# A change to a kernel

A Trainium2 kernel in raw Bass. Each change is traced through the code before it is run; then its result is given, and at the end why.

## The inputs

From the reference program:

~~~python
kernel_name = 'mk_adj_preln_d2_adj_r2_410171'
_drawn_inputs = setup_inputs
def setup_inputs(seed: int=0):
    np.random.seed(seed)
    _w = jnp.asarray
    def _rec_inputs():
        import jax
        import jax.numpy as jnp
        _gk = jax.random.key(seed)
        x = -0.0003929 + 0.9999 * jax.random.normal(jax.random.fold_in(_gk, 1), (8, 1024, 256), jnp.float32)
        _a = jax.random.bernoulli(jax.random.fold_in(_gk, 2), 0.00195312, (8, 1024, 1024))
        _a = jnp.logical_or(_a, jnp.swapaxes(_a, -1, -2))
        _a = jnp.logical_or(_a, jnp.eye(1024, dtype=bool))
        _af = _a.astype(jnp.float32)
        _af = _af * jax.random.uniform(jax.random.fold_in(_gk, 3), (8, 1024, 1024), jnp.float32, 0.05, 1)
        adj = _af
        return (x, adj)
    x, adj = _rec_inputs()
    def _L0_gnn_setup():
        import jax, jax.numpy as jnp
        import numpy as np
        B, N, C_IN, C_OUT = (8, 2048, 256, 256)
        key = jax.random.key(seed)
        k1, k2, k3, k4 = jax.random.split(key, 4)
        node_features = jax.random.normal(k1, (B, N, C_IN), dtype=jnp.float32)
        adj_matrix = jax.random.uniform(k2, (B, N, N), dtype=jnp.float32)
        W = jax.random.normal(k3, (C_IN, C_OUT), dtype=jnp.float32) / np.sqrt(C_IN)
        b = jax.random.normal(k4, (C_OUT,), dtype=jnp.float32) * 0.01
        return {'node_features': node_features, 'adj_matrix': adj_matrix, 'W': W, 'b': b}
    _L0_gnn_all = _L0_gnn_setup()
    _L0_gnn_in = {k: v for k, v in _L0_gnn_all.items() if k in ('W', 'b')}
    del _L0_gnn_all
    def _L1_gnn_setup():
        import jax, jax.numpy as jnp
        import numpy as np
        B, N, D = (8, 1024, 256)
        key = jax.random.key(seed)
        ks = jax.random.split(key, 8)
        scale = 0.5 / np.sqrt(D)
        x = jax.random.normal(ks[0], (B, N, D), dtype=jnp.float32)
        adj = jax.random.uniform(ks[1], (B, N, N), dtype=jnp.float32)
        Wq_w = jax.random.normal(ks[2], (D, D), dtype=jnp.float32) * scale
        Wk_w = jax.random.normal(ks[3], (D, D), dtype=jnp.float32) * scale
        Wv_w = jax.random.normal(ks[4], (D, D), dtype=jnp.float32) * scale
        Wq_b = jnp.zeros((D,), dtype=jnp.float32)
        Wk_b = jnp.zeros((D,), dtype=jnp.float32)
        Wv_b = jnp.zeros((D,), dtype=jnp.float32)
        return {'x': x, 'adj': adj, 'Wq_w': Wq_w, 'Wq_b': Wq_b, 'Wk_w': Wk_w, 'Wk_b': Wk_b, 'Wv_w': Wv_w, 'Wv_b': Wv_b}
    _L1_gnn_all = _L1_gnn_setup()
    _L1_gnn_in = {k: v for k, v in _L1_gnn_all.items() if k in ('Wq_w', 'Wq_b', 'Wk_w', 'Wk_b', 'Wv_w', 'Wv_b')}
    del _L1_gnn_all
    return {'x': x, 'adj': adj, 'L0_gnn_W': _L0_gnn_in['W'], 'L0_gnn_b': _L0_gnn_in['b'], 'L1_gnn_Wq_w': _L1_gnn_in['Wq_w'], 'L1_gnn_Wq_b': _L1_gnn_in['Wq_b'], 'L1_gnn_Wk_w': _L1_gnn_in['Wk_w'], 'L1_gnn_Wk_b': _L1_gnn_in['Wk_b'], 'L1_gnn_Wv_w': _L1_gnn_in['Wv_w'], 'L1_gnn_Wv_b': _L1_gnn_in['Wv_b']}
def setup_inputs(seed=0):
    import zlib
    import numpy as np
    out = dict(_drawn_inputs(seed))
    spreads = {'L1_gnn_Wq_b': (0.0, 0.1), 'L1_gnn_Wk_b': (0.0, 0.8), 'L1_gnn_Wv_b': (0.0, 0.1)}
    factors = {'L0_gnn_b': 6.888}
    for name, (base, spread) in spreads.items():
        noise = np.random.default_rng([zlib.crc32(name.encode()), seed]).standard_normal(out[name].shape)
        drawn = base * np.exp(spread * noise) if base else spread * noise
        out[name] = jnp.asarray(drawn.astype(out[name].dtype))
    for name, factor in factors.items():
        out[name] = (out[name] * factor).astype(out[name].dtype)
    return out
~~~

## The kernel

This version passes the check below. Parts that the changes do not touch are left out, as marked.

~~~python
import concourse.bass as bass
from concourse import mybir
from contextlib import ExitStack
F32 = mybir.dt.float32
F32R = mybir.dt.float32r
ALU = mybir.AluOpType
ACT = mybir.ActivationFunctionType
P = 128
EPS = 1e-5
AHEAD, LEAD = 4, 2
RING = 16 + AHEAD
HALVES = 6
SIDE = {(6, 1): ("y", 1, 0), (6, 3): ("y", 1, 1), (8, 1): ("h", 1, 0), (8, 3): ("h", 1, 1),
        (9, 3): ("v", 1, 0), (10, 3): ("v", 1, 1), (11, 2): ("z", 1, 0), (12, 1): ("z", 1, 1),
        (12, 3): ("v", 1, 2), (13, 2): ("v", 1, 3), (14, 1): ("y", 1, 2), (14, 3): ("y", 1, 3),
        (0, 1): ("h", 0, 2), (0, 3): ("h", 0, 3), (1, 3): ("z", 0, 2), (2, 2): ("z", 0, 3),
        (3, 1): ("v", 0, 4), (4, 1): ("v", 0, 5), (4, 3): ("v", 0, 6), (5, 2): ("v", 0, 7)}
FIRST = {(0, 1): None, (0, 3): None, (1, 1): ("h", 0, 2), (1, 3): ("h", 0, 3), (2, 2): ("z", 0, 2),
         (3, 1): ("z", 0, 3), (3, 3): ("v", 0, 4)}
LAST = {(1, 3): None, (2, 2): ("z", 0, 2), (3, 1): ("z", 0, 3), (3, 3): ("v", 0, 4)}
SUMS = {1: [(1, 1)], 3: [(1, 2)], 4: [(1, 3)], 6: [(1, 4), (1, 5)], 8: [(1, 6)], 9: [(1, 7)], 14: [(2, 0)]}
H0 = {11: (2, 2), 12: (2, 3), 14: (2, 4), 0: (1, 5), 2: (1, 6), 3: (1, 7)}
H0_AHEAD = {10: (2, 0), 11: (2, 1)}
XB = {11: (2, 0), 13: (2, 1), 1: (1, 2), 5: (1, 3)}
X1B = {8: (1, 0), 9: (1, 1), 0: (0, 2), 2: (0, 3)}
STATS = {3: (0, 2), 4: (2, 4), 8: (4, 6), 10: (6, 8)}
def build(nc, x, adj, w0, b0, wq, bq, wk, bk, wv, bv, out):
    B, N, C = x.shape
    CH = C // P
    Q = 512
    NC = N // Q
    KT = N // P
    QT = Q // P
    TILES = NC * KT
    VW = C + 2
    assert (CH, NC, KT, QT, TILES) == (2, 2, 8, 4, 16)
    G, R, W = 4, 32, Q // 4
# ... lines 38 to 41 left out
    LOAD = 16 * G
    with ExitStack() as ctx:
        def sb(name, shape, dt=F32):
            return ctx.enter_context(nc.sbuf_tensor(name, shape, dt))
        def ps(name, shape):
            return ctx.enter_context(nc.psum_tensor(name, shape, F32))
        def sem(name):
            return ctx.enter_context(nc.semaphore(name))
        rows = sb("rows", [P, 2, G * QT, W])
        nat = sb("nat", [P, 2, N])
        a_t = sb("a_t", [P, RING, Q])
        hi = sb("hi", [P, 4, Q], F32R)
        lo = sb("lo", [P, 4, Q], F32R)
# ... lines 55 to 75 left out
        nm0 = sb("nm0", [P, NC, QT])
        rstd0 = sb("rstd0", [P, NC, QT])
        nmr0 = sb("nmr0", [P, NC, QT])
        st1 = sb("st1", [P, 2, 6])
        mv1 = sb("mv1", [P, 2, 2, 2])
        ve1 = sb("ve1", [P, 2, 2])
        nm1 = sb("nm1", [P, 2, 2])
        rstd1 = sb("rstd1", [P, 2, 2])
        nmr1 = sb("nmr1", [P, 2, 2])
        pad = sb("pad", [P, 1])
        ident = sb("ident", [P, P])
        ones = sb("ones", [P, P])
        ones_r = sb("ones_r", [P, P], F32R)
        sums = sb("sums", [P, Q])
        mhalf = sb("mhalf", [P, QT])
        w_hi = sb("w_hi", [P, CH, C], F32R)
        w_lo = sb("w_lo", [P, CH, C], F32R)
        m_hi = sb("m_hi", [P, CH, C], F32R)
        m_lo = sb("m_lo", [P, CH, C], F32R)
        wv_hi = sb("wv_hi", [P, CH, VW], F32R)
        wv_lo = sb("wv_lo", [P, CH, VW], F32R)
        b0_all = sb("b0_all", [P, C])
        bv_all = sb("bv_all", [P, C])
        bqk = sb("bqk", [P, 2, CH])
        bprod = sb("bprod", [P, CH])
        bz = sb("bz", [P, CH])
# ... lines 102 to 105 left out
        wv_f = xs[:, 22:24, :]
        bank_t = ps("bank_t", [P, Q])
        bank_s = ps("bank_s", [P, Q])
        agg = ps("agg", [P, CH, Q])
        att = ps("att", [P, QT, Q])
        rows_in = [sem(f"rows_in{h}") for h in range(2)]
        nat_in = [sem(f"nat_in{u}") for u in range(2)]
        x_got = [sem(f"x_got{c}") for c in range(NC)]
        weights_in = sem("weights_in")
        biases_in = sem("biases_in")
        stored = sem("stored")
        ident_zero = sem("ident_zero")
        ident_ready = sem("ident_ready")
        ones_ready = sem("ones_ready")
        sums_done = sem("sums_done")
        sums_ready = sem("sums_ready")
        sums_turned = sem("sums_turned")
        bprod_ready = sem("bprod_ready")
        setup_pe = sem("setup_pe")
        setup_dve = sem("setup_dve")
        w_ready = sem("w_ready")
        weights_ready = sem("weights_ready")
        ah_done = sem("ah_done")
        y_done = sem("y_done")
        ht_done = sem("ht_done")
        z_done = sem("z_done")
        v_done = sem("v_done")
        s_done = sem("s_done")
        pv_done = sem("pv_done")
# ... lines 135 to 150 left out
        rinv0_ready = sem("rinv0_ready")
# ... lines 152 to 158 left out
        bn0 = sem("bn0")
# ... lines 160 to 172 left out
        def nth(per, batch, n, by=1):
            return max((batch * per + n + 1) * by, 0)
        def x_tile(a, r):
            return (2 * a + r // QT) % HALVES * QT + r % QT
        def side_at(b, t, pos):
            own = FIRST if b == 0 else LAST if b == B - 1 else {}
            place = own[(t, pos)] if (t, pos) in own else SIDE.get((t, pos))
            if place is None:
                return None
            kind, later, n = place
            return (kind, b + later, n) if b + later < B else None
        def weight_buf(b, t):
            return t % 4 if b == B - 1 else t % 2
        def adj_buf(n):
            return n % 4 if n < TILES else 2 + n % 2
        def score_bank(b, t):
            return (bank_s[:, :], agg[:, 0], agg[:, 1])[t % 3] if b == B - 1 else bank_s[:, :]
        def side_bank(kind, n, x):
            if n > 0 or x >= (2 if kind in ("h", "z") else QT):
                return bank_t[:, :]
            return {"y": (bank_s[:, :], bank_t[:, :], att[:, 0], att[:, 1]),
                    "h": (bank_s[:, :], bank_t[:, :]),
                    "z": (att[:, 0], att[:, 1]),
                    "v": (att[:, 2], att[:, 3], bank_s[:, :], bank_t[:, :])}[kind][x]
        block = ctx.enter_context(nc.Block())
        @block.sync
        def _(sp):
            def load_rows(chunk):
                a, c, h = chunk // 4, chunk // 2 % 2, chunk % 2
                if chunk > 1:
                    sp.wait_ge(a_t_ready, 4 * (chunk - 1))
                for g in (0, 2, 1, 3):
                    sp.dma_start(rows[R * g:R * g + R, h], adj_v[a, c, h, g]).then_inc(rows_in[h], 16)
            def load_nat(a, k):
                unit = KT * a + k - QT
                if unit > 1:
                    sp.wait_ge(rsum_ready, unit - 1)
                for g in (0, 2, 1, 3):
                    sp.dma_start(nat[R * g:R * g + R, unit % 2],
                                 nat_v[a, k // QT, k % QT, g]).then_inc(nat_in[unit % 2], 16)
            def load_x(a, c):
                s = x_tile(a, QT * c)
                if 2 * a + c >= HALVES:
                    sp.wait_ge(stored, (2 * a + c - HALVES + 1) * LOAD)
                elif a == 2:
                    sp.wait_ge(setup_pe, 1)
                    sp.wait_ge(w_ready, 1)
                for g in (0, 2, 1, 3):
                    sp.dma_start(xs[R * g:R * g + R, s:s + QT], x_v[a, c, g]).then_inc(x_got[c], 16)
            def store(a, c):
                s = x_tile(a, QT * c)
                sp.wait_ge(out_ready, nth(NC, a, c, QT))
                for g in (0, 2, 1, 3):
                    sp.dma_start(out_v[a, c, g], xs[R * g:R * g + R, s:s + QT]).then_inc(stored, 16)
            for g in range(2):
                sp.dma_start(xs[R * g:R * g + R, 0:QT], x_v[0, 0, g]).then_inc(x_got[0], 16)
            for g in range(2):
                sp.dma_start(rows[R * g:R * g + R, 0], adj_v[0, 0, 0, g]).then_inc(rows_in[0], 16)
            for g in range(2):
                sp.dma_start(xs[R * g:R * g + R, QT:2 * QT], x_v[0, 1, g]).then_inc(x_got[1], 16)
            for g in range(2):
                sp.dma_start(rows[R * g:R * g + R, 1], adj_v[0, 0, 1, g]).then_inc(rows_in[1], 16)
            sp.dma_start(b0_all[:, :], b0.rearrange("(a d) -> a d", a=1)
                         .to_broadcast([P, C])).then_inc(biases_in, 16)
            sp.dma_start(bv_all[:, :], bv.rearrange("(a d) -> a d", a=1)
                         .to_broadcast([P, C])).then_inc(biases_in, 16)
            with nc.allow_non_contiguous_dma(reason="two vectors of 256 down the partitions"):
                sp.dma_start(bqk[:, 0], bq.rearrange("(t p) -> p t", p=P)).then_inc(biases_in, 16)
                sp.dma_start(bqk[:, 1], bk.rearrange("(t p) -> p t", p=P)).then_inc(biases_in, 16)
            for dst, src in ((w_f, w0), (wq_f, wq), (wk_f, wk), (wv_f, wv)):
                sp.dma_start(dst, src.rearrange("(t p) d -> p t d", p=P)).then_inc(weights_in, 16)
            load_rows(2)
            load_rows(3)
            load_nat(0, 4)
            load_nat(0, 5)
            load_x(1, 0)
            load_rows(4)
            load_x(1, 1)
            load_nat(0, 6)
            load_nat(0, 7)
            load_rows(5)
            load_nat(1, 0)
            load_nat(1, 1)
            load_rows(6)
            load_nat(1, 2)
            for b in range(B):
                for t in range(TILES):
                    if t % 4 == 3 and 4 * b + t // 4 + 7 < 4 * B:
                        load_rows(4 * b + t // 4 + 7)
                    if t == 0 and b + 2 < B:
                        load_x(b + 2, 0)
# ... lines 264 to 273 left out
            s = x_tile(B - 1, QT)
            for part in range(2):
                sp.wait_ge(out_ready, nth(NC, B - 1, 0, QT) + 2 * part + 2)
                for g in range(2):
                    sp.dma_start(out_v[B - 1, 1, g][:, 2 * part:2 * part + 2],
                                 xs[R * g:R * g + R, s + 2 * part:s + 2 * part + 2]).then_inc(stored, 16)
            sp.wait_ge(stored, nth(NC, B - 1, 0, LOAD) + 2 * LOAD)
        @block.gpsimd
        def _(pool):
            def rstd_x(a, c):
                pool.wait_ge(st0_ready, nth(NC, a, c))
                pool.wait_ge(h0_hi_ready, nth(KT, a - 1, QT * c + QT - 1))
                pool.tensor_tensor(rstd0[:, c], ve0[:, c], mhalf[:, 0:QT], ALU.pow).then_inc(pow0, 1)
                pool.wait_ge(pow0, nth(NC, a, c))
                pool.tensor_tensor(nmr0[:, c], nm0[:, c], rstd0[:, c], ALU.mult).then_inc(ln0_ready, 1)
            def rstd_x1(a, n):
                pool.wait_ge(st1_ready, nth(4, a, n))
                pool.tensor_tensor(rstd1[:, n % 2], ve1[:, n % 2], mhalf[:, 0:2],
                                   ALU.pow).then_inc(pow1, 1)
                pool.wait_ge(pow1, nth(4, a, n))
                pool.tensor_tensor(nmr1[:, n % 2], nm1[:, n % 2], rstd1[:, n % 2],
                                   ALU.mult).then_inc(ln1_ready, 1)
            def adj_lo(n):
                pool.wait_ge(a_hi_ready, n + 1)
                pool.tensor_tensor(lo[:, adj_buf(n)], a_t[:, n % RING], hi[:, adj_buf(n)],
                                   ALU.subtract).then_inc(a_lo_ready, 1)
            def add_b0(a, pair):
                s = x_tile(a, 2 * pair)
                pool.wait_ge(biases_in, 4 * 16)
                pool.wait_ge(h0_ready, nth(KT, a, 2 * pair + 1))
                pool.tensor_tensor(xs[:, s:s + 2], xs[:, s:s + 2],
                                   b0_all[:, None, :].to_broadcast([P, 2, C]),
                                   ALU.add).then_inc(xb_ready, 1)
            def add_bv(a, pair):
                s = x_tile(a, 2 * pair)
                pool.wait_ge(h1_ready, nth(KT, a, 2 * pair + 1))
                pool.tensor_tensor(xs[:, s:s + 2], xs[:, s:s + 2],
                                   bv_all[:, None, :].to_broadcast([P, 2, C]),
                                   ALU.add).then_inc(x1b_ready, 1)
            pool.memset(ident[:, :], 0.0).then_inc(ident_zero, 1)
            pool.memset(mhalf[:, :], -0.5)
            pool.wait_ge(ident_zero, 1)
            pool.affine_select(out=ident[:, :], in_=ident[:, :], compare_op=ALU.not_equal,
                               fill=1.0, base=0, pattern=[[-1, P]],
                               channel_multiplier=1).then_inc(ident_ready, 1)
            pool.wait_ge(ident_ready, 1)
            rstd_x(0, 0)
            adj_lo(0)
# ... lines 322 to 371 left out
        def _(act):
            def h0_relu(a, r):
                c, s = r // QT, x_tile(a, r)
                act.wait_ge(ln0_ready, nth(NC, a, c))
                act.wait_ge(h0_ready, nth(KT, a, r - 2))
                act.activation(hf[:, r % 2], xs[:, s], ACT.Relu,
                               bias=nmr0[:, c, r % QT:r % QT + 1],
                               scale=rstd0[:, c, r % QT:r % QT + 1]).then_inc(hf_ready, 1)
                act.wait_ge(ah_done, nth(TILES, a - 1, KT + r))
                act.activation(h0_hi[:, r], xs[:, s], ACT.Relu,
                               bias=nmr0[:, c, r % QT:r % QT + 1],
                               scale=rstd0[:, c, r % QT:r % QT + 1]).then_inc(h0_hi_ready, 1)
            def row_sums(a, k):
                unit = KT * a + k - QT
                act.wait_ge(nat_in[unit % 2], (unit // 2 + 1) * LOAD)
                act.wait_ge(rinv0_ready, nth(NC, a - 1, k // QT))
                act.activation(nat[:, unit % 2], nat[:, unit % 2], ACT.Copy,
                               accum_out=rsum[:, k:k + 1]).then_inc(rsum_ready, 1)
            def adj_hi(n):
                act.wait_ge(a_t_ready, n + 1)
                act.wait_ge(ah_done, max(n - 3, 0) if n < TILES else n - 1)
                act.activation(hi[:, adj_buf(n)], a_t[:, n % RING], ACT.Copy).then_inc(a_hi_ready, 1)
            def g_split(a, c):
                act.wait_ge(ah_done, nth(TILES, a, KT * c + KT - 1))
                for k in range(CH):
                    act.activation(g_hi[:, k], agg[:, k], ACT.Copy).then_inc(g_hi_ready, 1)
            def h1_relu(a, n):
                act.wait_ge(ln1_ready, nth(4, a, n))
                if n % 2 == 0:
                    act.wait_ge(ht_done, nth(4, a, n - 1))
                for k in range(2):
                    act.activation(h1[:, 2 * (n % 2) + k], xs[:, x_tile(a, 2 * n + k)], ACT.Relu,
                                   bias=nmr1[:, n % 2, k:k + 1],
                                   scale=rstd1[:, n % 2, k:k + 1]).then_inc(h1_ready, 1)
            def side_hi(side):
                if side is None or side[0] == "y":
                    return
                kind, a, n = side
                bank = side_bank(*side)
                cols = slice(Q * (n // 2), Q * (n // 2) + Q)
                if kind == "h":
                    act.wait_ge(ht_done, nth(4, a, n))
                    act.activation(ht_hi[:, n % 2, cols], bank, ACT.Copy).then_inc(ht_hi_ready, 1)
                elif kind == "z":
                    act.wait_ge(z_done, nth(4, a, n))
                    act.activation(z_hi[:, n % 2, cols], bank, ACT.Identity,
                                   bias=bz[:, n % 2:n % 2 + 1]).then_inc(z_hi_ready, 1)
                else:
                    act.wait_ge(v_done, nth(KT, a, n))
                    act.activation(v_hi[:, n, 0:C], bank[:, 0:C], ACT.Copy).then_inc(v_hi_ready, 1)
            for g in range(2, G):
                act.dma_start(xs[R * g:R * g + R, 0:QT], x_v[0, 0, g]).then_inc(x_got[0], 16)
            for g in range(2, G):
                act.dma_start(rows[R * g:R * g + R, 0], adj_v[0, 0, 0, g]).then_inc(rows_in[0], 16)
            for g in range(2, G):
                act.dma_start(xs[R * g:R * g + R, QT:2 * QT], x_v[0, 1, g]).then_inc(x_got[1], 16)
            for g in range(2, G):
                act.dma_start(rows[R * g:R * g + R, 1], adj_v[0, 0, 1, g]).then_inc(rows_in[1], 16)
            for n in range(KT):
                h0_relu(0, n)
                adj_hi(n)
            adj_hi(8)
            adj_hi(9)
            adj_hi(10)
            g_split(0, 0)
            act.wait_ge(sums_done, 1)
            act.activation(sums[:, :], bank_s[:, :], ACT.Copy).then_inc(sums_ready, 1)
            adj_hi(11)
            row_sums(0, 4)
            row_sums(0, 5)
            adj_hi(12)
            h1_relu(0, 0)
            adj_hi(13)
            h1_relu(0, 1)
            adj_hi(14)
            side_hi(("h", 0, 0))
            side_hi(("h", 0, 1))
            adj_hi(15)
            row_sums(0, 6)
            row_sums(0, 7)
            h0_relu(1, 0)
            side_hi(("z", 0, 0))
            side_hi(("z", 0, 1))
            adj_hi(16)
            h0_relu(1, 1)
            g_split(0, 1)
            side_hi(("v", 0, 0))
            side_hi(("v", 0, 1))
            adj_hi(17)
            side_hi(("v", 0, 2))
            side_hi(("v", 0, 3))
            h0_relu(1, 2)
            h0_relu(1, 3)
            h0_relu(1, 4)
            adj_hi(18)
            h1_relu(0, 2)
            adj_hi(19)
            for b in range(B):
                for t in range(TILES):
# ... lines 471 to 486 left out
                    act.wait_ge(p_ready, nth(TILES, b, t))
                    act.activation(hi[:, w], pf[:, t % 2], ACT.Copy).then_inc(p_hi_ready, 1)
                    n = TILES * (b + 1) + t + AHEAD
                    if n < TILES * B:
# ... lines 491 to 502 left out
            for part in range(2):
                act.wait_ge(out_ready, nth(NC, B - 1, 0, QT) + 2 * part + 2)
                for g in range(2, G):
                    act.dma_start(out_v[B - 1, 1, g][:, 2 * part:2 * part + 2],
                                  xs[R * g:R * g + R, s + 2 * part:s + 2 * part + 2]).then_inc(stored, 16)
        @block.vector
        def _(dve):
            def h0_split(a, r):
                dve.wait_ge(hf_ready, nth(KT, a, r))
                dve.wait_ge(h0_hi_ready, nth(KT, a, r))
                dve.tensor_tensor(h0_lo[:, r], hf[:, r % 2], h0_hi[:, r],
                                  ALU.subtract).then_inc(h0_ready, 1)
            def stats_x(a, r0, r1):
                dve.wait_ge(x_got[r0 // QT], nth(1, a, 0, LOAD))
                for r in range(r0, r1):
                    dve.bn_stats(st0[:, r % QT], xs[:, x_tile(a, r)]).then_inc(bn0, 1)
                if r1 % QT:
                    return
                c = r0 // QT
                dve.wait_ge(bn0, nth(KT, a, r1 - 1))
                dve.memset(pad[:, :], 0.0)
                for r in range(QT):
                    dve.bn_aggr(mv0[:, c, r], st0[:, r]).then_inc(mv0_ready, 1)
                dve.wait_ge(ln0_ready, nth(NC, a - 1, c))
                dve.wait_ge(mv0_ready, nth(KT, a, QT * c + QT - 1))
                dve.tensor_scalar(ve0[:, c], mv0[:, c, :, 1], EPS, None, ALU.add)
                dve.tensor_scalar(nm0[:, c], mv0[:, c, :, 0], -1.0, None, ALU.mult).then_inc(st0_ready, 1)
            def transpose_tile(n):
                if n % QT == 0:
                    dve.wait_ge(rows_in[n // QT % 2], (n // QT // 2 + 1) * LOAD)
                cols = slice(R * (n % QT), R * (n % QT) + R)
                dve.transpose(a_t[:, n % RING].rearrange("p (k q r) -> p k q r", k=QT, q=G),
                              rows[:, n // QT % 2, :, cols].rearrange("p (q k) r -> p k q r", q=G),
                              ).then_inc(a_t_ready, 1)
            def g_rest(a, c):
                for k in range(CH):
                    dve.wait_ge(g_hi_ready, nth(4, a, 2 * c + k))
                    dve.tensor_tensor(g_lo[:, k], agg[:, k], g_hi[:, k],
                                      ALU.subtract).then_inc(g_lo_ready, 1)
            def invert_sums(a, c):
                if a > 0 or c > 0:
                    dve.wait_ge(rsum_ready, nth(KT, a, QT * c + QT - 1 - QT))
                    dve.reciprocal(rinv0[:, :], rsum[:, QT * c:QT * c + QT]).then_inc(rinv0_ready, 1)
                else:
                    dve.wait_ge(sums_turned, 1)
                    dve.reciprocal(rinv0[:, :], bank_t[:, 0:QT]).then_inc(rinv0_ready, 1)
            def layer0_end(a, n):
                bank = side_bank("y", a, n)
                dve.wait_ge(y_done, nth(4, a, n))
                dve.wait_ge(rinv0_ready, nth(NC, a, n // 2))
                dve.wait_ge(xb_ready, nth(4, a, n))
                for k in range(2):
                    r = 2 * n + k
                    s = x_tile(a, r)
                    ins = dve.scalar_tensor_tensor(xs[:, s], bank[:, C * k:C * k + C],
                                                   rinv0[:, r % QT:r % QT + 1], xs[:, s],
                                                   ALU.mult, ALU.add)
                ins.then_inc(x1_ready, 1)
                dve.wait_ge(x1_ready, nth(4, a, n))
                for k in range(2):
                    dve.bn_stats(st1[:, k], xs[:, x_tile(a, 2 * n + k)]).then_inc(bn1, 1)
                dve.wait_ge(bn1, nth(KT, a, 2 * n + 1))
                dve.memset(pad[:, :], 0.0)
                for k in range(2):
                    dve.bn_aggr(mv1[:, n % 2, k], st1[:, k]).then_inc(mv1_ready, 1)
                dve.wait_ge(mv1_ready, nth(KT, a, 2 * n + 1))
                dve.tensor_scalar(ve1[:, n % 2], mv1[:, n % 2, :, 1], EPS, None, ALU.add)
                dve.tensor_scalar(nm1[:, n % 2], mv1[:, n % 2, :, 0], -1.0, None,
                                  ALU.mult).then_inc(st1_ready, 1)
            def side_lo(side):
                if side is None:
                    return
                kind, a, n = side
                bank = side_bank(*side)
                cols = slice(Q * (n // 2), Q * (n // 2) + Q)
                if kind == "y":
                    layer0_end(a, n)
                elif kind == "h":
                    dve.wait_ge(ht_hi_ready, nth(4, a, n))
                    dve.tensor_tensor(ht_lo[:, n % 2, cols], bank, ht_hi[:, n % 2, cols],
                                      ALU.subtract).then_inc(ht_lo_ready, 1)
                elif kind == "z":
                    dve.wait_ge(z_hi_ready, nth(4, a, n))
                    dve.scalar_tensor_tensor(z_lo[:, n % 2, cols], bank, bz[:, n % 2:n % 2 + 1],
                                             z_hi[:, n % 2, cols], ALU.add,
                                             ALU.subtract).then_inc(z_lo_ready, 1)
                else:
                    dve.wait_ge(v_hi_ready, nth(KT, a, n))
                    dve.tensor_scalar(gk[:, n:n + 1], bank[:, C:C + 1], s0[:, 0:1], None,
                                      ALU.add).then_inc(gk_ready, 1)
                    dve.tensor_tensor(v_lo[:, n], bank[:, 0:C], v_hi[:, n, 0:C],
                                      ALU.subtract).then_inc(v_lo_ready, 1)
            def output(a, c):
                dve.wait_ge(pv_done, nth(TILES, a, KT * c + KT - 1))
                dve.wait_ge(x1b_ready, nth(4, a, 2 * c + 1))
                dve.reciprocal(rinv1[:, :], att[:, :, C]).then_inc(rinv1_ready, 1)
                dve.wait_ge(rinv1_ready, nth(NC, a, c))
                for r in range(QT):
                    s = x_tile(a, QT * c + r)
                    dve.scalar_tensor_tensor(xs[:, s], att[:, r, 0:C], rinv1[:, r:r + 1],
                                             xs[:, s], ALU.mult, ALU.add).then_inc(out_ready, 1)
            def output_last():
                a, c = B - 1, NC - 1
                dve.wait_ge(x1b_ready, nth(4, a, 3))
                for r in range(QT):
                    s = x_tile(a, QT * c + r)
                    dve.wait_ge(last_row, r + 1)
                    dve.reciprocal(rinv1[:, r:r + 1], att[:, r, C:C + 1]).then_inc(rinv1_ready, 1)
                    dve.wait_ge(rinv1_ready, nth(NC, a, c - 1) + r + 1)
                    dve.scalar_tensor_tensor(xs[:, s], att[:, r, 0:C], rinv1[:, r:r + 1],
                                             xs[:, s], ALU.mult, ALU.add).then_inc(out_ready, 1)
            links = [0]
            def link(ins):
                links[0] += 1
                ins.then_inc(setup_dve, 1)
                dve.wait_ge(setup_dve, links[0])
            def split_w():
                dve.wait_ge(biases_in, 4 * 16)
                dve.wait_ge(weights_in, 4 * 16)
                dve.tensor_tensor(bprod[:, :], bqk[:, 0], bqk[:, 1], ALU.mult).then_inc(bprod_ready, 1)
                link(dve.tensor_copy(w_hi[:, :, :], w_f))
                dve.tensor_tensor(w_lo[:, :, :], w_f, w_hi[:, :, :], ALU.subtract).then_inc(w_ready, 1)
            def split_products(k):
                dve.wait_ge(setup_pe, 1)
                dve.tensor_copy(m_hi[:, k], att[:, k, 0:C])
                link(dve.tensor_copy(wv_hi[:, k, 0:C + 1], att[:, CH + k, 0:C + 1]))
                dve.tensor_tensor(m_lo[:, k], att[:, k, 0:C], m_hi[:, k], ALU.subtract)
                dve.tensor_tensor(wv_lo[:, k, 0:C + 1], att[:, CH + k, 0:C + 1],
                                  wv_hi[:, k, 0:C + 1], ALU.subtract)
                if k:
                    link(dve.tensor_copy(bz[:, :], att[:, 0, C:C + CH]))
                    dve.tensor_copy(s0[:, :], att[:, 0, C + CH:C + CH + 1]).then_inc(weights_ready, 1)
                    dve.wait_ge(weights_ready, 1)
            dve.memset(ones[:, :], 1.0)
            dve.memset(ones_r[:, :].bitcast(F32), 1.0).then_inc(ones_ready, 1)
            dve.memset(v_hi[:, :, C:VW].bitcast(F32), 1.0)
            dve.memset(wv_hi[:, :, C + 1:VW].bitcast(F32), 0.0)
            dve.memset(wv_lo[:, :, C + 1:VW].bitcast(F32), 0.0)
            stats_x(0, 0, 4)
            transpose_tile(0)
            transpose_tile(1)
            h0_split(0, 0)
            transpose_tile(2)
            stats_x(0, 4, 8)
            h0_split(0, 1)
            for r in range(2, 7):
                transpose_tile(r + 1)
                h0_split(0, r)
            h0_split(0, 7)
            split_w()
            for n in range(8, 12):
                transpose_tile(n)
            g_rest(0, 0)
            transpose_tile(12)
            transpose_tile(13)
            split_products(0)
            invert_sums(0, 0)
            transpose_tile(14)
            transpose_tile(15)
            layer0_end(0, 0)
            layer0_end(0, 1)
            split_products(1)
            stats_x(1, 0, 4)
            side_lo(("h", 0, 0))
            side_lo(("h", 0, 1))
            stats_x(1, 4, 8)
            transpose_tile(16)
            transpose_tile(17)
            h0_split(1, 0)
            side_lo(("z", 0, 0))
            side_lo(("z", 0, 1))
            h0_split(1, 1)
            transpose_tile(18)
            g_rest(0, 1)
            for r in range(QT):
                side_lo(("v", 0, r))
            h0_split(1, 2)
            invert_sums(0, 1)
            layer0_end(0, 2)
            h0_split(1, 3)
            layer0_end(0, 3)
            transpose_tile(19)
            h0_split(1, 4)
# ... lines 686 to 714 left out
        def _(pe):
            def three(dst, l_hi, l_lo, r_hi, r_lo, start, stop):
                n = r_lo.shape[-1]
                pe.matmul(dst, l_hi, r_hi, start=start, stop=False)
                pe.matmul(dst[:, 0:n], l_hi, r_lo, start=False, stop=False)
                return pe.matmul(dst, l_lo, r_hi, start=False, stop=stop)
            def weight_products():
                pe.wait_ge(bprod_ready, 1)
                pe.wait_ge(biases_in, 4 * 16)
                pe.wait_ge(weights_in, 4 * 16)
                for k in range(CH):
                    ch = slice(P * k, P * k + P)
                    for o in range(CH):
                        pe.matmul(att[:, k, 0:C], wk_f[:, o, ch], wq_f[:, o, :],
                                  start=(o == 0), stop=(o == CH - 1))
                    for o in range(CH):
                        pe.transpose(att[:, CH + k, P * o:P * o + P], wv_f[:, o, ch], ident[:, :])
                    for o in range(CH):
                        pe.matmul(att[:, CH + k, C:C + 1], wk_f[:, o, ch], bqk[:, 0, o:o + 1],
                                  start=(o == 0), stop=(o == CH - 1))
                for k in range(CH):
                    for o in range(CH):
                        pe.matmul(att[:, 0, C + k:C + k + 1], wq_f[:, o, P * k:P * k + P],
                                  bqk[:, 1, o:o + 1], start=(o == 0), stop=(o == CH - 1))
                for o in range(CH):
                    mm = pe.matmul(att[:, 0, C + CH:C + CH + 1], ones[:, :], bprod[:, o:o + 1],
                                   start=(o == 0), stop=(o == CH - 1))
                mm.then_inc(setup_pe, 1)
            def sum_rows(n):
                pe.matmul(bank_s[:, :], ones_r[:, :], hi[:, adj_buf(n)], start=(n == 0), stop=False)
                return pe.matmul(bank_s[:, :], ones_r[:, :], lo[:, adj_buf(n)], start=False,
                                 stop=(n == KT - 1))
            def turn_sums():
                pe.wait_ge(sums_ready, 1)
                for k in range(QT):
                    mm = pe.matmul(bank_t[:, k:k + 1], sums[0:1, P * k:P * k + P], ones[0:1, 0:1],
                                   start=True, stop=True)
                mm.then_inc(sums_turned, 1)
            def scores(b, t):
                c, kt = t // KT, t % KT
                if b == B - 1 and t in (1, 2):
                    pe.wait_ge(g_lo_ready, nth(4, b, 3))
                elif b == B - 1 and t > 2:
                    pe.wait_ge(p_ready, nth(TILES, b, t - 3))
                else:
                    pe.wait_ge(p_ready, nth(TILES, b, t - 1))
                if b == 0 and t == 0:
                    pe.wait_ge(v_lo_ready, nth(KT, b, 2))
                if kt % QT == 0 and c == 0:
                    pe.wait_ge(z_lo_ready, nth(4, b, 2 * (kt // QT) + 1))
                rows_t = slice(P * kt, P * kt + P)
                for k in range(CH):
                    mm = three(score_bank(b, t), z_hi[:, k, rows_t], z_lo[:, k, rows_t],
                               ht_hi[:, k, Q * c:Q * c + Q], ht_lo[:, k, Q * c:Q * c + Q],
                               k == 0, k == CH - 1)
                mm.then_inc(s_done, 1)
            def aggregate(n):
                a, tile = n // TILES, n % TILES
                m = tile % KT
                if m == 0:
                    pe.wait_ge(g_lo_ready, nth(4, a, 2 * (tile // KT) - 1))
                if tile < KT:
                    pe.wait_ge(h0_ready, nth(KT, a, m))
                pe.wait_ge(a_lo_ready, n + 1)
                if n < KT:
                    mm = sum_rows(n)
                    if n == KT - 1:
                        mm.then_inc(sums_done, 1)
                for k in range(CH):
                    ch = slice(P * k, P * k + P)
                    mm = three(agg[:, k], h0_hi[:, m, ch], h0_lo[:, m, ch],
                               hi[:, adj_buf(n)], lo[:, adj_buf(n)], m == 0, m == KT - 1)
                mm.then_inc(ah_done, 1)
            def values(b, t):
                kt, w = t % KT, weight_buf(b, t)
                if b == 0 and t == 0:
                    pe.wait_ge(x1_ready, nth(4, b, 3))
                    pe.wait_ge(v_lo_ready, nth(KT, b, 1))
                pe.wait_ge(v_lo_ready, nth(KT, b, kt))
                pe.wait_ge(p_lo_ready, nth(TILES, b, t))
                for r in range(QT):
                    q = slice(P * r, P * r + P)
                    if kt == 0 and b + t > 0:
                        pe.wait_ge(out_ready, (NC * b + t // KT - 1) * QT + r + 1)
                    mm = three(att[:, r, 0:VW], hi[:, w, q], lo[:, w, q],
                               v_hi[:, kt], v_lo[:, kt], kt == 0, kt == KT - 1)
                    if b == B - 1 and t == TILES - 1:
                        mm.then_inc(last_row, 1)
                if b < B - 1 or t < TILES - 1:
                    mm.then_inc(pv_done, 1)
            def bank_free(kind, a, n):
                if a == 0 and kind == "y" and n == 0:
                    pe.wait_ge(sums_ready, 1)
                elif a == 0 and kind == "y" and n == 1:
                    pe.wait_ge(rinv0_ready, 1)
                elif a == 0 and kind == "y":
                    pe.wait_ge(z_lo_ready, n - 1)
                elif a == 0 and kind == "h" and n < 2:
                    pe.wait_ge(x1_ready, n + 1)
                elif a == 0 and kind == "h" and n == 2:
                    pe.wait_ge(v_lo_ready, 4)
                elif a == 0 and kind == "z" and n < 2 or a == 0 and kind == "v" and n < 2:
                    pe.wait_ge(weights_ready, 1)
                elif a == 0 and kind == "v" and n in (2, 3):
                    pe.wait_ge(ht_lo_ready, n - 1)
                elif kind == "y" and n % 2 == 0:
                    pe.wait_ge(v_lo_ready, nth(KT, a, 2 * n - 1))
                elif kind == "y":
                    pe.wait_ge(x1_ready, nth(4, a, n - 1))
                elif kind == "h" and n % 2 == 0:
                    pe.wait_ge(x1_ready, nth(4, a, n + 1))
                elif kind == "h":
                    pe.wait_ge(ht_lo_ready, nth(4, a, n - 1))
                elif kind == "z" and n == 0:
                    pe.wait_ge(v_lo_ready, nth(KT, a, 1))
                elif kind == "z" and n == 2:
                    pe.wait_ge(ht_lo_ready, nth(4, a, 3))
                elif kind == "z":
                    pe.wait_ge(z_lo_ready, nth(4, a, n - 1))
                elif n == 0:
                    pe.wait_ge(ht_lo_ready, nth(4, a, 1))
                elif n in (2, 4):
                    pe.wait_ge(z_lo_ready, nth(4, a, n - 1))
                else:
                    pe.wait_ge(v_lo_ready, nth(KT, a, n - 1))
            def side(op):
                if op is None:
                    return
                kind, a, n = op
                bank = side_bank(*op)
                if kind == "y":
                    pe.wait_ge(w_ready, 1)
                    pe.wait_ge(g_lo_ready, nth(4, a, 2 * (n // 2) + 1))
                    bank_free(*op)
                    for r in range(2):
                        q = slice(P * (2 * (n % 2) + r), P * (2 * (n % 2) + r) + P)
                        for k in range(CH):
                            mm = three(bank[:, C * r:C * r + C], g_hi[:, k, q], g_lo[:, k, q],
                                       w_hi[:, k], w_lo[:, k], k == 0, k == CH - 1)
                    mm.then_inc(y_done, 1)
                elif kind == "h":
                    pe.wait_ge(h1_ready, nth(KT, a, QT * (n // 2) + QT - 1))
                    bank_free(*op)
                    for r in range(QT):
                        mm = pe.transpose(bank[:, P * r:P * r + P],
                                          h1[:, r, P * (n % 2):P * (n % 2) + P], ident[:, :])
                    mm.then_inc(ht_done, 1)
                elif kind == "z":
                    dd = slice(P * (n % 2), P * (n % 2) + P)
                    cols = slice(Q * (n // 2), Q * (n // 2) + Q)
                    bank_free(*op)
                    for k in range(CH):
                        pe.wait_ge(ht_lo_ready, nth(4, a, 2 * (n // 2) + k))
                        mm = three(bank, m_hi[:, k, dd], m_lo[:, k, dd],
                                   ht_hi[:, k, cols], ht_lo[:, k, cols], k == 0, k == CH - 1)
                    mm.then_inc(z_done, 1)
                else:
                    pe.wait_ge(ht_lo_ready, nth(4, a, 2 * (n // QT) + 1))
                    bank_free(*op)
                    rows_n = slice(P * n, P * n + P)
                    for k in range(CH):
                        mm = three(bank[:, 0:VW], ht_hi[:, k, rows_n], ht_lo[:, k, rows_n],
                                   wv_hi[:, k], wv_lo[:, k], k == 0, k == CH - 1)
                    mm.then_inc(v_done, 1)
            pe.wait_ge(ident_ready, 1)
            pe.wait_ge(ones_ready, 1)
            for n in range(8):
                aggregate(n)
            weight_products()
            turn_sums()
            side(("y", 0, 0))
            side(("y", 0, 1))
            for n in range(8, 12):
                aggregate(n)
            side(("h", 0, 0))
            side(("h", 0, 1))
            aggregate(12)
            aggregate(13)
            side(("z", 0, 0))
            side(("z", 0, 1))
            aggregate(14)
            aggregate(15)
# ... lines 897 to 924 left out
_INS = ["x", "adj", "L0_gnn_W", "L0_gnn_b", "L1_gnn_Wq_w", "L1_gnn_Wq_b", "L1_gnn_Wk_w",
        "L1_gnn_Wk_b", "L1_gnn_Wv_w", "L1_gnn_Wv_b"]
def kernel(**inputs):
# ... lines 928 to 932 left out
    for name in _INS:
        a = _np.ascontiguousarray(inputs[name])
        arrays[f"in_{name}_dram"] = a
        args.append(nc.dram_tensor(f"in_{name}_dram", a.shape, mybir.dt.from_np(a.dtype),
                                   kind="ExternalInput").ap())
    out = nc.dram_tensor("out_dram", inputs["x"].shape, F32, kind="ExternalOutput").ap()
# ... lines 939 to 942 left out
~~~

## The check

Each version is built for the chip and then run in the instruction-level simulator with its race detector on. The run must end, and the outputs must be finite and agree with the reference within bounds. A version can fail by a data race, a semaphore race, a deadlock, NaN or inf, wrong values, a read of memory that it has not written, or a refusal by the build. The simulator fills memory that was never written with NaN and refuses most reads of bytes that still belong to an earlier tile. The race detector takes semaphore waits and drains, with what follows from them, as order. Queue order serves between TensorE's matmuls and transposes, except in the row-tile case below; on another engine it does not order a compute instruction's write after an earlier compute instruction's read, whatever the distance. It also counts as data races, when nothing orders them, two engines on one PSUM bank and 32-partition quadrant, reads included; two matmuls from different row tiles of one tiling mode into one bank and quadrant; and two Pool instructions in which different Q7 cores both read or both write the same 16 partitions, the cores being counted from each operand's start partition. A wait on an engine's compute instruction covers its earlier compute instructions. Most reads of SBUF or PSUM bytes last written under another tensor's name are refused, padding included.

## Change 1, to the kernel above

~~~diff
--- before.py
+++ after.py
@@ -5,6 +5,7 @@
 F32R = mybir.dt.float32r
 ALU = mybir.AluOpType
 ACT = mybir.ActivationFunctionType
+AXIS = mybir.AxisListType.X
 P = 128
 EPS = 1e-5
 AHEAD, LEAD = 4, 2
@@ -85,8 +86,9 @@
         pad = sb("pad", [P, 1])
         ident = sb("ident", [P, P])
         ones = sb("ones", [P, P])
-        ones_r = sb("ones_r", [P, P], F32R)
-        sums = sb("sums", [P, Q])
+        pick = sb("pick", [P, 7 * R])
+        part = sb("part", [P, 2, G * QT])
+        parts = sb("parts", [P, G * QT])
         mhalf = sb("mhalf", [P, QT])
         w_hi = sb("w_hi", [P, CH, C], F32R)
         w_lo = sb("w_lo", [P, CH, C], F32R)
@@ -117,9 +119,11 @@
         ident_zero = sem("ident_zero")
         ident_ready = sem("ident_ready")
         ones_ready = sem("ones_ready")
+        pick_zero = sem("pick_zero")
+        pick_ready = sem("pick_ready")
+        part_ready = sem("part_ready")
+        parts_ready = sem("parts_ready")
         sums_done = sem("sums_done")
-        sums_ready = sem("sums_ready")
-        sums_turned = sem("sums_turned")
         bprod_ready = sem("bprod_ready")
         setup_pe = sem("setup_pe")
         setup_dve = sem("setup_dve")
@@ -201,6 +205,8 @@
                 a, c, h = chunk // 4, chunk // 2 % 2, chunk % 2
                 if chunk > 1:
                     sp.wait_ge(a_t_ready, 4 * (chunk - 1))
+                if chunk in (2, 3):
+                    sp.wait_ge(part_ready, chunk - 1)
                 for g in (0, 2, 1, 3):
                     sp.dma_start(rows[R * g:R * g + R, h], adj_v[a, c, h, g]).then_inc(rows_in[h], 16)
             def load_nat(a, k):
@@ -241,11 +247,11 @@
                 sp.dma_start(bqk[:, 1], bk.rearrange("(t p) -> p t", p=P)).then_inc(biases_in, 16)
             for dst, src in ((w_f, w0), (wq_f, wq), (wk_f, wk), (wv_f, wv)):
                 sp.dma_start(dst, src.rearrange("(t p) d -> p t d", p=P)).then_inc(weights_in, 16)
-            load_rows(2)
-            load_rows(3)
             load_nat(0, 4)
             load_nat(0, 5)
             load_x(1, 0)
+            load_rows(2)
+            load_rows(3)
             load_rows(4)
             load_x(1, 1)
             load_nat(0, 6)
@@ -434,8 +440,6 @@
             adj_hi(9)
             adj_hi(10)
             g_split(0, 0)
-            act.wait_ge(sums_done, 1)
-            act.activation(sums[:, :], bank_s[:, :], ACT.Copy).then_inc(sums_ready, 1)
             adj_hi(11)
             row_sums(0, 4)
             row_sums(0, 5)
@@ -544,7 +548,7 @@
                     dve.wait_ge(rsum_ready, nth(KT, a, QT * c + QT - 1 - QT))
                     dve.reciprocal(rinv0[:, :], rsum[:, QT * c:QT * c + QT]).then_inc(rinv0_ready, 1)
                 else:
-                    dve.wait_ge(sums_turned, 1)
+                    dve.wait_ge(sums_done, 1)
                     dve.reciprocal(rinv0[:, :], bank_t[:, 0:QT]).then_inc(rinv0_ready, 1)
             def layer0_end(a, n):
                 bank = side_bank("y", a, n)
@@ -633,11 +637,18 @@
                     link(dve.tensor_copy(bz[:, :], att[:, 0, C:C + CH]))
                     dve.tensor_copy(s0[:, :], att[:, 0, C + CH:C + CH + 1]).then_inc(weights_ready, 1)
                     dve.wait_ge(weights_ready, 1)
-            dve.memset(ones[:, :], 1.0)
-            dve.memset(ones_r[:, :].bitcast(F32), 1.0).then_inc(ones_ready, 1)
+            def add_rows(h):
+                dve.wait_ge(rows_in[h], LOAD)
+                dve.tensor_reduce(part[:, h], rows[:, h], AXIS, ALU.add).then_inc(part_ready, 1)
+            dve.memset(ones[:, :], 1.0).then_inc(ones_ready, 1)
+            dve.memset(pick[:, :], 0.0).then_inc(pick_zero, 1)
             dve.memset(v_hi[:, :, C:VW].bitcast(F32), 1.0)
             dve.memset(wv_hi[:, :, C + 1:VW].bitcast(F32), 0.0)
             dve.memset(wv_lo[:, :, C + 1:VW].bitcast(F32), 0.0)
+            dve.wait_ge(pick_zero, 1)
+            dve.wait_ge(ident_ready, 1)
+            dve.tensor_reduce(pick[:, 3 * R:4 * R], ident[:, :].rearrange("p (g r) -> p r g", g=G), AXIS,
+                              ALU.add).then_inc(pick_ready, 1)
             stats_x(0, 0, 4)
             transpose_tile(0)
             transpose_tile(1)
@@ -648,20 +659,24 @@
             for r in range(2, 7):
                 transpose_tile(r + 1)
                 h0_split(0, r)
+            add_rows(0)
             h0_split(0, 7)
             split_w()
+            add_rows(1)
+            dve.wait_ge(part_ready, 2)
+            dve.tensor_tensor(parts[:, :], part[:, 0], part[:, 1], ALU.add).then_inc(parts_ready, 1)
+            g_rest(0, 0)
             for n in range(8, 12):
                 transpose_tile(n)
-            g_rest(0, 0)
+            invert_sums(0, 0)
+            split_products(0)
+            layer0_end(0, 0)
             transpose_tile(12)
+            layer0_end(0, 1)
             transpose_tile(13)
-            split_products(0)
-            invert_sums(0, 0)
+            split_products(1)
             transpose_tile(14)
             transpose_tile(15)
-            layer0_end(0, 0)
-            layer0_end(0, 1)
-            split_products(1)
             stats_x(1, 0, 4)
             side_lo(("h", 0, 0))
             side_lo(("h", 0, 1))
@@ -740,16 +755,13 @@
                     mm = pe.matmul(att[:, 0, C + CH:C + CH + 1], ones[:, :], bprod[:, o:o + 1],
                                    start=(o == 0), stop=(o == CH - 1))
                 mm.then_inc(setup_pe, 1)
-            def sum_rows(n):
-                pe.matmul(bank_s[:, :], ones_r[:, :], hi[:, adj_buf(n)], start=(n == 0), stop=False)
-                return pe.matmul(bank_s[:, :], ones_r[:, :], lo[:, adj_buf(n)], start=False,
-                                 stop=(n == KT - 1))
-            def turn_sums():
-                pe.wait_ge(sums_ready, 1)
-                for k in range(QT):
-                    mm = pe.matmul(bank_t[:, k:k + 1], sums[0:1, P * k:P * k + P], ones[0:1, 0:1],
-                                   start=True, stop=True)
-                mm.then_inc(sums_turned, 1)
+            def collect_sums():
+                pe.wait_ge(parts_ready, 1)
+                pe.wait_ge(pick_ready, 1)
+                for q in range(G):
+                    mm = pe.matmul(bank_t[:, 0:QT], pick[:, R * (G - 1 - q):R * (G - 1 - q) + P],
+                                   parts[:, QT * q:QT * q + QT], start=(q == 0), stop=(q == G - 1))
+                mm.then_inc(sums_done, 1)
             def scores(b, t):
                 c, kt = t // KT, t % KT
                 if b == B - 1 and t in (1, 2):
@@ -776,10 +788,6 @@
                 if tile < KT:
                     pe.wait_ge(h0_ready, nth(KT, a, m))
                 pe.wait_ge(a_lo_ready, n + 1)
-                if n < KT:
-                    mm = sum_rows(n)
-                    if n == KT - 1:
-                        mm.then_inc(sums_done, 1)
                 for k in range(CH):
                     ch = slice(P * k, P * k + P)
                     mm = three(agg[:, k], h0_hi[:, m, ch], h0_lo[:, m, ch],
@@ -804,7 +812,7 @@
                     mm.then_inc(pv_done, 1)
             def bank_free(kind, a, n):
                 if a == 0 and kind == "y" and n == 0:
-                    pe.wait_ge(sums_ready, 1)
+                    pass
                 elif a == 0 and kind == "y" and n == 1:
                     pe.wait_ge(rinv0_ready, 1)
                 elif a == 0 and kind == "y":
@@ -881,7 +889,7 @@
             for n in range(8):
                 aggregate(n)
             weight_products()
-            turn_sums()
+            collect_sums()
             side(("y", 0, 0))
             side(("y", 0, 1))
             for n in range(8, 12):
~~~

### Trace

1. The hunks in order.
- Header: `AXIS` is added.
- SBUF: `ones_r` and `sums` go; `pick` [128, 224], `part` [128, 2, 16] and `parts` [128, 16] come, all F32.
- Semaphores: `pick_zero`, `pick_ready`, `part_ready` and `parts_ready` come; `sums_ready` and `sums_turned` go.
- `load_rows`: chunks 2 and 3 also wait on `part_ready`.
- SP: `load_rows(2)` and `load_rows(3)` move behind two `load_nat` calls and `load_x(1, 0)`.
- ACT: the copy of `bank_s` into `sums` goes, with its `sums_done` wait.
- DVE: `invert_sums(0, 0)` waits on `sums_done`; `add_rows` is new; `pick` is built; the startup order is rearranged, with `g_rest(0, 0)` now ahead of `transpose_tile(8..11)`.
- PE: `sum_rows` and `turn_sums` go, `collect_sums` comes; `bank_free` for ("y", 0, 0) no longer waits.

2. Is the new row-sum arithmetic right? `pick[:, 3 * R:4 * R]` receives, for column r, the sum over g of `ident[p, 32g + r]`, which is 1 where p mod 32 = r. For q = 0 the stationary slice is columns 96 to 223, so its ones sit at m = 0..31. For q = 2 it is columns 32 to 159, with ones at m = 64..95. For q = 3 it is columns 0 to 127, with ones at m = 96..127. Output [32q + r, k] is therefore the sum over the four partitions congruent to r of `parts[p, 4q + k]`. The transpose reads `rows` as "p (q k) r" and writes "p (k q r)", so column 128k + 32q + i of `a_t` comes from free index 4q + k. `tensor_reduce` over 128 columns, two halves and four partition groups covers 1024 terms. The layout agrees with `rinv0[:, r % QT]`.

3. Are the new operands written first? `pick` gets a memset, then `dve.wait_ge(pick_zero, 1)` and `dve.wait_ge(ident_ready, 1)` precede the reduce. `part` is written by both `add_rows` calls, and `dve.wait_ge(part_ready, 2)` precedes the add into `parts`. PE waits for `parts_ready` and `pick_ready`. All operands start at partition 0 and are F32, like other matmuls already printed. No stale read here.

4. Can chunk 2 or 3 overwrite `rows` under a reduce? `load_rows(2)` waits for `a_t_ready` 4 and `part_ready` 1; `load_rows(3)` waits for 8 and 2. `add_rows(0)` and `add_rows(1)` make those increments on completion. The later DMA increments of `rows_in[h]` also come only after the reduce that waited for LOAD = 64. Both ordered.

5. Does the SP move block anything? `load_nat(0, 4)` and `load_nat(0, 5)` are units 0 and 1, without a wait; `load_x(1, 0)` has 2 * 1 + 0 = 2, below HALVES, and a is not 2, so no wait. SP then reaches `load_rows(2)`, which needs the transposes 0 to 3 and `add_rows(0)`. Those sit early on DVE. SP itself holds no cycle.

6. Removed waits: the `bank_s` copy on ACT disappears along with the only early writer of `bank_s`, so ("y", 0, 0) is the first user of that bank and needs no predecessor. ("y", 0, 1) uses `bank_t`, and still waits for `rinv0_ready` 1 after the reciprocal. That pair closes.

7. Next, the DVE order. Can `g_rest(0, 0)` finish where it now stands? Its first line is `dve.wait_ge(g_hi_ready, nth(4, a, 2 * c + k))`; for a = c = k = 0 that is 1. DVE has by then issued `transpose_tile(0)`, `(1)`, `(2)` and, in the loop r = 2..6, tiles 3 to 7. The value of `a_t_ready` is 8, and its only printed increment is in `transpose_tile`. Tiles 8 to 11 follow `g_rest` in the DVE program.

8. Who raises `g_hi_ready`? `g_split(0, 0)` on ACT, after `act.wait_ge(ah_done, 8)`. The ACT program is the loop n = 0..7 of `h0_relu` and `adj_hi`, then `adj_hi(8)`, `adj_hi(9)`, `adj_hi(10)`, then `g_split(0, 0)`. The diff leaves those lines in place: its ACT hunk shows `adj_hi(9)`, `adj_hi(10)` and `g_split(0, 0)` as context.

9. With numbers, `adj_hi(8)` begins with `act.wait_ge(a_t_ready, n + 1)`, which is `a_t_ready` >= 9. The ninth increment comes from `transpose_tile(8)`. DVE issues that only after both trips of `g_rest(0, 0)`, the first of which needs `g_hi_ready` >= 1. ACT issues `g_split` only after `adj_hi(8)` passes. Each engine runs its waits in program order, so ACT waits for DVE at 9 and DVE waits for ACT at 1.

10. Could anything break the circle? In the old order, `for n in range(8, 12): transpose_tile(n)` stood before `g_rest(0, 0)`, raising `a_t_ready` to 12, enough for `adj_hi(8)` to `(10)` with 9, 10 and 11. Another source of `g_hi_ready` on ACT is a `g_split` further down the same blocked queue. Pool's left-out lines cannot advance ACT's own wait on `a_t_ready`, and DVE is the engine that transposes. The cycle stands on every schedule.

11. How far do the others go? PE aggregates tiles 0 to 7, since hi and lo of those exist, then runs `weight_products` and `collect_sums`; `parts` was computed before `g_rest`. It then stops in ("y", 0, 0) at `g_lo_ready` >= 2. SP gets through chunk 3 and stops at `a_t_ready` >= 12. Before the stop, no unordered pair came out of the new accesses: `bank_t` has only PE as user until `invert_sums`, and `agg` has no reader yet.

12. Remaining places, briefly: `split_products` is separated by `layer0_end` and transposes, and still opens with `setup_pe`; its second call raises `weights_ready`, but none of this is reached. Left out: DVE lines 686 to 714 and Pool lines 322 to 371, all past the point of the stop or irrelevant to it.

13. Weighing: the sums are correct and the new buffers are ordered, but ACT at `adj_hi(8)` and DVE at `g_rest(0, 0)` wait for each other for certain in the first batch. The forecast is a deadlock, met before any value reaches the output.

Verdict before the run: it deadlocks (chance of passing: 2 in 100).

### Result

The version failed with a semaphore race.

~~~text
SemaphoreRace: SP (I-76) increments semaphore 104:x_got0 from 64 to 80 and is not ordered after DVE (I-3462)'s wait for it >= 64, which can be met by SP (I-52) (incremented it to 16), Activation (I-1561) (incremented it to 32), SP (I-53) (incremented it to 48), Activation (I-1562) (incremented it to 64) and also by Activation (I-1561) (incremented it to 32), SP (I-53) (incremented it to 48), Activation (I-1562) (incremented it to 64) and this update: on hardware the wait may pass after either.
~~~

## Trying a fix

SP I-76 is the first DMA of `load_x(1, 0)`, raising `x_got0` from 64 to 80. DVE's wait for 64 opens `stats_x(0, 0, 4)`. Once moved ahead of `load_rows(2)`, `load_x(1, 0)` lost the earlier `a_t_ready` >= 4, and neither `load_nat` before it waits. So I-76 may land before I-52 and stand in for its 16. SP must first learn that DVE passed that wait: `a_t_ready` >= 1 does so, since `transpose_tile(0)` follows `stats_x(0, 0, 4)`, and the new SP order stays. `load_x(1, 1)` follows `load_rows(4)` and its 12, so it is safe. Steps 7 to 10 found a separate real deadlock, not reached by the message; `g_rest(0, 0)` must return behind transposes 8 to 11.

~~~diff
--- before.py
+++ after.py
@@ -250,4 +250,5 @@
             load_nat(0, 4)
             load_nat(0, 5)
+            sp.wait_ge(a_t_ready, 1)
             load_x(1, 0)
             load_rows(2)
@@ -666,7 +667,7 @@
             dve.wait_ge(part_ready, 2)
             dve.tensor_tensor(parts[:, :], part[:, 0], part[:, 1], ALU.add).then_inc(parts_ready, 1)
-            g_rest(0, 0)
             for n in range(8, 12):
                 transpose_tile(n)
+            g_rest(0, 0)
             invert_sums(0, 0)
             split_products(0)
~~~

The first transpose's increment comes after DVE's wait for 64, so I-76 is ordered after it. With transposes 8 to 11 first, ACT passes `adj_hi(10)` and reaches `g_split(0, 0)`. `load_rows(2)` needs only `add_rows(0)`, which precedes them. The remaining risk is `layer0_end(0, 0)`, now ahead of `transpose_tile(12)`: a left-out Pool line could place `add_b0` behind `adj_lo(12)`. That is unlikely, so a pass is likely. Chance of passing: 82 in 100.

The patched version passed the check.

The run confirms that the patched version passes; it was not run on a chip. `sp.wait_ge(a_t_ready, 1)` cures the race, and `load_x(1, 0)` stays ahead of `load_rows(2)` but now follows the first transpose. The cause's "must return" is too strong: `g_split(0, 0)` ahead of `adj_hi(8)` would also break the cycle. So is "SP must first learn": ordering I-76 after the four increments that the wait was meant to count would serve as well. `load_rows(2)` needs not only `add_rows(0)` but also `a_t_ready` >= 4, from transposes 0 to 3, which also precede transposes 8 to 11. The early `g_rest(0, 0)` is given up; no run tested that hunk alone.

## Why change 1 failed

For a wait for at least a count, an increment that it did not count is safe when ordered after the wait, or after the increments it counted. `load_x(1, 0)` had neither order. The passing kernel had the first through `load_rows(2)`.

The Trainium skill's page "DMA: Bandwidth & Descriptors" states the hazard: when two DMAs in flight share one semaphore, a wait can pass before the earlier one's data has landed. A chip could take statistics of rows of `x` that had not arrived (not run).

The trace in hindsight. Step 5 asked too little. It noted "`load_x(1, 0)` has 2 * 1 + 0 = 2, below HALVES, and a is not 2, so no wait" and asked only whether SP could block. Comparing `.then_inc(x_got[c], 16)` with `dve.wait_ge(x_got[r0 // QT], nth(1, a, 0, LOAD))` would have shown the shared count. Step 6 listed the waits of removed blocks, but not those lost by reordering. Step 11's claim of no unordered pair looked only at banks.

The cycle of steps 7 to 10 holds in the code, but no run shows it. Step 13 ranked it first, yet the early DMA comes sooner.

To carry over. When a DMA moves ahead of others on its queue, list the waits it used to follow, and check that each increment it makes is still ordered after every earlier wait on that semaphore, or after the increments that wait counts.
